# A change to a kernel

A Trainium2 kernel in raw Bass. Each change is traced through the code before it is run; then its result is given, and at the end why.

## The inputs

From the reference program:

~~~python
kernel_name = 'mk_adaln_d2_jaxref_r8_a2eda2'
~~~

The reference program's inputs, by name, type and shape:

~~~text
L0_attn_tokens: float32 [32, 256, 128]
L0_attn_norm_w: float32 [128]
L0_attn_Wq: float32 [128, 1024]
L0_attn_Wkv: float32 [128, 1024]
L0_attn_Wout: float32 [512, 128]
L0_attn_q_gamma: float32 [16, 64]
L0_attn_k_gamma: float32 [8, 64]
L0_ffn_gate_w: float32 [16, 128]
L0_ffn_bias_e: float32 [16]
L0_ffn_up_w: float32 [16, 64, 128]
L0_ffn_down_w: float32 [16, 128, 64]
L0_ffn_shared_up: float32 [256, 128]
L0_ffn_shared_down: float32 [128, 256]
L0_c: float32 [32, 128]
L0_wmod: float32 [128, 768]
L1_attn_W_DQ: float32 [128, 32]
L1_attn_W_UQ: float32 [32, 128]
L1_attn_W_QR: float32 [32, 64]
L1_attn_W_DKV: float32 [128, 32]
L1_attn_W_UK: float32 [32, 128]
L1_attn_W_UV: float32 [32, 128]
L1_attn_W_KR: float32 [128, 4]
L1_attn_W_O: float32 [128, 128]
L1_ffn_w1_w: float32 [512, 128]
L1_ffn_w1_s: float32 [512]
L1_ffn_w2_w: float32 [512, 128]
L1_ffn_w2_s: float32 [512]
L1_ffn_h1_w: float32 [512, 512]
L1_ffn_h1_s: float32 [512]
L1_ffn_h2_w: float32 [512, 512]
L1_ffn_h2_s: float32 [512]
L1_ffn_w3_w: float32 [128, 512]
L1_ffn_w3_s: float32 [128]
L1_c: float32 [32, 128]
L1_wmod: float32 [128, 768]
~~~

## The kernel

This version passes the check below. Parts that the changes do not touch are left out, as marked.

~~~python
from contextlib import ExitStack
import numpy as np
import concourse.bass as bass
from concourse import mybir
F32 = mybir.dt.float32
F16 = mybir.dt.float16
I32 = mybir.dt.int32
ALU = mybir.AluOpType
ACT = mybir.ActivationFunctionType
AX = mybir.AxisListType
P = 128
B, N, D = 32, 256, 128
TT = N // P
TILES = B * TT
LN_EPS = 1e-5
QH, KH, DH = 16, 8, 64
G2 = QH // KH
HPG = 4
GROUPS = QH // HPG
QW, KW = QH * DH, KH * DH
# ... lines 21 to 30 left out
BANK = 512
class Weights:
    def __init__(self, nc, ctx, name, **tensors):
        self.tensors = {key: ctx.enter_context(nc.sbuf_tensor(f"{name}_{key}", list(shape), F32))
                        for key, shape in tensors.items()}
        self.s_loaded = ctx.enter_context(nc.semaphore(name + "_loaded"))
    def __getitem__(self, key):
        return self.tensors[key]
def tensors(nc, ctx, name, dt=F32, **shapes):
    return {key: ctx.enter_context(nc.sbuf_tensor(f"{name}_{key}", list(shape), dt)) for key, shape in shapes.items()}
X_LOADS = 8
class Core:
    def __init__(self, nc, ctx):
        def sb(name, shape, dt=F32):
            return ctx.enter_context(nc.sbuf_tensor(name, shape, dt))
# ... lines 46 to 54 left out
        self.mod = sb("mod", [P, 2, 6, B])
        self.id32 = sb("id32", [P, P])
        self.id16 = sb("id16", [P, P], F16)
RSQRT_MAGIC = float(0x5F3759DF)
def ln_scales(dve, c, s_ln, at, tiles):
    r, s, a, b = (x[:, tiles] for x in (c.rs, c.var, c.tmp, c.half))
    dve.tensor_scalar(s, c.mv[:, tiles, 1], LN_EPS, None, ALU.add).then_inc(s_ln, 1)
    dve.wait_ge(s_ln, at + 1)
    dve.tensor_scalar(r.bitcast(I32), s.bitcast(I32), -0.5, RSQRT_MAGIC, ALU.mult, ALU.add).then_inc(s_ln, 1)
    dve.wait_ge(s_ln, at + 2)
    dve.tensor_tensor(a, r, r, ALU.mult).then_inc(s_ln, 1)
    dve.wait_ge(s_ln, at + 3)
    dve.tensor_tensor(a, a, s, ALU.mult).then_inc(s_ln, 1)
    dve.wait_ge(s_ln, at + 4)
    dve.scalar_tensor_tensor(b, a, -10.0 / 3.0, a, ALU.add, ALU.mult).then_inc(s_ln, 1)
    dve.wait_ge(s_ln, at + 5)
    dve.scalar_tensor_tensor(r, b, 5.0, r, ALU.add, ALU.mult).then_inc(s_ln, 1)
    dve.wait_ge(s_ln, at + 6)
    dve.tensor_tensor(a, r, s, ALU.mult).then_inc(s_ln, 1)
    dve.wait_ge(s_ln, at + 7)
    dve.scalar_tensor_tensor(b, a, -0.375 * 0.0703125, r, ALU.mult, ALU.mult).then_inc(s_ln, 1)
    dve.wait_ge(s_ln, at + 8)
    dve.scalar_tensor_tensor(r, b, 0.5625, r, ALU.add, ALU.mult).then_inc(s_ln, 1)
    dve.wait_ge(s_ln, at + 9)
LN_STEPS = 9
def normalise(dve, c, out, tile):
    return dve.tensor_scalar(out, c.x[:, tile, :], c.mv[:, tile, 0:1], c.rs[:, tile:tile + 1],
                             ALU.subtract, ALU.mult)
def keep_busy(pe, c, bank, turns):
    for _ in range(turns):
        pe.transpose(bank[:, 0:P], c.id32[:, :], c.id32[:, :])
ADD_STEPS = 3
# ... lines 87 to 102 left out
def setup(nc, c, ins, weights):
    with ExitStack() as ctx:
        def sb(name, shape, dt=F32):
            return ctx.enter_context(nc.sbuf_tensor(name, shape, dt))
        def sem(name):
            return ctx.enter_context(nc.semaphore("su_" + name))
# ... lines 109 to 121 left out
        s_in, s_prep = sem("in"), sem("prep")
        block = ctx.enter_context(nc.Block())
        @block.sync
        def _(sp):
# ... lines 126 to 130 left out
            attention0_load_first(sp, weights, ins, s_first)
            attention0_load(sp, weights, ins)
            sp.wait_ge(s_prep, 2)
            sp.dma_start(weights["by_sample"], weights["rows"][:, :, :]).then_inc(weights.s_loaded, 16)
            load_x(sp, c, ins, 1)
        @block.gpsimd
# ... lines 137 to 142 stand in the diff
                                 base=0, pattern=[[-1, P]], channel_multiplier=1).then_inc(s_id, 1)
        @block.scalar
        def _(act):
            for l in range(2):
                act.wait_ge(s_c[l], 16)
                act.activation(sg[l][:, :], cin[l][:, :], ACT.Exp, scale=-1.0).then_inc(s_exp, 1)
            act.wait_ge(s_first, 16 * ATTENTION0_FIRST)
            act.activation(weights["wq"][:, :], weights["wq"][:, :], ACT.Copy, scale=weights["nw"][:, 0:1]).then_inc(s_prep, 1)
            act.wait_ge(s_cT, 2)
            act.activation(weights["rows"][:, :, :].rearrange("b a d -> b (a d)"), psw[0:B, D:3 * D], ACT.Copy).then_inc(s_prep, 1)
            act.activation(weights["wkv"][:, :], weights["wkv"][:, :], ACT.Copy, scale=weights["nw"][:, 0:1]).then_inc(s_prep, 1)
# ... lines 154 to 174 left out
        def _(dve):
# ... lines 176 to 199 left out
            out = c.mod[:, :, :, :].rearrange("p l (h j) b -> p l h j b", h=2)
            dve.tensor_copy(out[:, :, :, 0, :], got[:, :, :, 0, :])
            dve.tensor_scalar(out[:, :, :, 1, :], got[:, :, :, 1, :], 1.0, None, ALU.add)
# ... lines 203 to 207 left out
            dve.wait_ge(s_gate, 2)
            dve.tensor_scalar(mag[:, :, :, :], mag[:, :, :, :], 0.25, None, ALU.max).then_inc(s_gate, 1)
# ... lines 210 to 220 stand in the diff
    sp.dma_start(w["nw"][:, :], ins["L0_attn_norm_w"].rearrange("(p a) -> p a", a=1)).then_inc(done, 16)
    sp.dma_start(w["wq"][:, :], ins["L0_attn_Wq"]).then_inc(done, 16)
    sp.dma_start(w["wkv"][:, :], ins["L0_attn_Wkv"]).then_inc(done, 16)
def attention0_load(sp, w, ins):
    sp.dma_start(w["gam"][:, 0:QW],
                 ins["L0_attn_q_gamma"].rearrange("h d -> (h d)").partition_broadcast(P)).then_inc(w.s_loaded, 16)
    sp.dma_start(w["gk"][:, :],
                 ins["L0_attn_k_gamma"].rearrange("h d -> (h d)").partition_broadcast(P)).then_inc(w.s_loaded, 16)
    sp.dma_start(w["wo"][:, :, :], ins["L0_attn_Wout"].rearrange("(j p) n -> p j n", p=P)).then_inc(w.s_loaded, 16)
def attention0(nc, c, weights, later, following):
    with ExitStack() as ctx:
        def sb(name, shape, dt=F32):
            return ctx.enter_context(nc.sbuf_tensor(name, shape, dt))
        def sem(name):
            return ctx.enter_context(nc.semaphore('a_' + name))
        wq, wkv, wo, gam, gk = (weights[key] for key in ('wq', 'wkv', 'wo', 'gam', 'gk'))
        QK = QW + KW
        VW = DH + 2
        heads = QH + KH
        MS = TT * heads
        LN = MS + TT
        SC = HPG * (N + P)
        PAIRS = KH
        qp, kp = sb('qp', [P, TT, QH, 2 * DH], F16), sb('kp', [P, TT, KH, 2 * DH], F16)
# ... lines 245 to 252 stand in the diff
        sq = sb('sq', [P, QK])
        qg = [sb(f'qg{k}', [P, TT, QK]) for k in range(2)]
# ... lines 255 to 260 left out
        rl = [sb(f'rl{k}', [P, TT, G2]) for k in range(2)]
        on = [sb(f'on{k}', [P, TT, G2, DH]) for k in range(2)]
        as_ = sb('as', [P, TT, KW])
        at = sb('at', [P, KW // P, N])
        og = sb('og', [D, N])
        pS = ctx.enter_context(nc.psum_tensor('a_pS', [P, 3 * BANK], F32))
        pO = [ctx.enter_context(nc.psum_tensor(f'a_pO{k}', [P, BANK], F32)) for k in range(2)]
        pW = [ctx.enter_context(nc.psum_tensor(f'a_pW{k}', [P, BANK], F32)) for k in range(3)]
# ... lines 269 to 272 left out
        s_prep, s_gam, s_ls, s_ln, s_turned, s_taken = (sem(x) for x in ('prep', 'gam', 'ls', 'ln', 'turned', 'taken'))
        s_xn, s_hm, s_xT, s_hT, s_ms, s_msv = (sem(x) for x in ('xn', 'hm', 'xT', 'hT', 'ms', 'msv'))
        s_mb = [sem(f'mb{k}') for k in range(3)]
# ... lines 276 to 281 left out
        s_aT, s_at, s_o, s_og, s_oT, s_st = (sem(x) for x in ('aT', 'at', 'o', 'og', 'oT', 'st'))
        block = ctx.enter_context(nc.Block())
        def sp_load_rows(sp, n):
            if n >= 3:
                sp.wait_ge(s_hm, 2 * (n - 2))
            sp.dma_start(mb[n % 3][:, :, :].rearrange('p a d -> p (a d)'),
                         by_sample[n].rearrange('a d -> (a d)').partition_broadcast(P)).then_inc(s_mb[n % 3], 16)
# ... lines 289 to 295 stand in the diff
                if n >= 2:
                    sp.wait_ge(s_sc, 4 * (n - 1))
                sp.wait_ge(s_ks, 2 * n + 2)
                sp.dma_start(k2[k][0:DH, :, :], k1[k][DH:P, :, :]).then_inc(s_k2, 16)
                sp.dma_start(k2[k][DH:P, :, :], k1[k][0:DH, :, :]).then_inc(s_k2, 16)
                if n + 3 < B:
# ... lines 302 to 307 stand in the diff
                pe.wait_ge(s_qg, 6 * n - 2)
            for t in range(TT):
                last = pe.transpose(pW[1][:, t * P:(t + 1) * P], hm[:, t, :], c.id32[:, :])
            last.then_inc(s_xT, 1)
# ... lines 312 to 443 left out
        def pe_turn_following(pe, m):
            if m == 0:
                pe.wait_ge(following.s_loaded, 16 * MOE_LOADS)
                pe.wait_ge(s_th, 4 * B)
            if m >= 3:
                pe.wait_ge(s_taken, m - 2)
            moe_turn(pe, c, following, m, pS[:, m % 3 * BANK:(m % 3 + 1) * BANK]).then_inc(s_turned, 1)
        def pe_out_back(pe, n):
            pe.wait_ge(s_og, n + 1)
            for t in range(TT):
                last = pe.transpose(pW[2][:, t * P:(t + 1) * P], og[:, t * P:(t + 1) * P], c.id32[:, :])
# ... lines 455 to 461 stand in the diff
                if 0 <= n - 1 < B:
                    if n == B:
# ... lines 464 to 518 left out
                if n == -1:
                    keep_busy(pe, c, pS, 8)
# ... lines 521 to 526 left out
                if 0 <= n + 2 < B:
                    pe_project_qk(pe, n + 2, 3)
# ... lines 529 to 539 stand in the diff
            if step == 0:
                dve.wait_ge(c.s_x[(n + 2) // SAMPLES_OF_LOAD], 16)
                if n >= 1:
                    dve.wait_ge(s_ln, 4 * n - 2)
                for t in range(TT):
                    last = dve.bn_stats(st[:, t, :], c.x[:, (n + 2) * TT + t, :])
            elif step == 1:
                if n >= 1:
                    dve.wait_ge(s_ln, 4 * n)
                dve.wait_ge(s_ln, 4 * n + 1)
                for t in range(TT):
                    last = dve.bn_aggr(ag[:, t, :], st[:, t, :])
            elif step == 2:
                dve.wait_ge(s_ln, 4 * n + 2)
                if n >= 2:
                    dve.wait_ge(s_f, 9 * n - 9)
                last = dve.tensor_scalar(ss[n % 2][:, LN:], ag[:, 0:TT, 1], LN_EPS, None, ALU.add)
            else:
# ... lines 558 to 563 stand in the diff
                dve.wait_ge(s_ln, 4 * (n - 2) + 4)
            if n >= 1:
                dve.wait_ge(s_hm, 2 * n - 1)
            for t in range(TT):
                tile = n * TT + t
                scale = c.rs[:, tile:tile + 1] if n < 2 else rr[:, LN + t:LN + t + 1]
                last = dve.tensor_scalar(xn[:, t, :], c.x[:, tile, :], c.mv[:, tile, 0:1], scale, ALU.subtract, ALU.mult)
            last.then_inc(s_xn, 1)
        def dve_mean_square(dve, n):
            dve.wait_ge(s_ms, TT * (n + 1))
# ... lines 574 to 586 left out
        def dve_sums(dve, n, t):
# ... lines 588 to 590 left out
            dve.tensor_reduce(ss[n % 2][:, t * heads:(t + 1) * heads], sq[:, :].rearrange('p (h d) -> p h d', d=DH), AX.X, ALU.add).then_inc(s_ss, 1)
        def dve_factors(dve, n, part):
            base = 9 * n
            s, r, a, b = (x[:, :] for x in (ss[n % 2], rr, t1, t2))
            if part == 0:
                dve.wait_ge(s_ss, 2 * n + 2)
                dve.wait_ge(s_msv, n + 1)
                dve.wait_ge(s_ln, min(4 * n + 3, 4 * (B - 2)))
                if n >= 1:
# ... lines 600 to 606 stand in the diff
                dve.wait_ge(s_f, base + 2)
                dve.tensor_tensor(a, a, s, ALU.mult).then_inc(s_f, 1)
                dve.wait_ge(s_f, base + 3)
                dve.scalar_tensor_tensor(b, a, -10.0 / 3.0, a, ALU.add, ALU.mult).then_inc(s_f, 1)
            else:
                dve.wait_ge(s_f, base + 4)
                dve.scalar_tensor_tensor(r, b, 5.0, r, ALU.add, ALU.mult).then_inc(s_f, 1)
# ... lines 614 to 637 left out
        def lower(eng, n, u, t, done):
            eng.wait_ge(s_hi, 4 * n + 2 * u + t + 1)
            to, x = ((kp, qg[n % 2][:, t, QW:]), (qp, qg[n % 2][:, t, 0:QW]))[u]
            eng.tensor_tensor(to[:, t, :, DH:2 * DH], x.rearrange('p (h d) -> p h d', d=DH), to[:, t, :, 0:DH], ALU.subtract).then_inc(done, 1)
        def dve_take_q(dve, n, i):
# ... lines 643 to 647 left out
            dve.tensor_copy(out, pW[QT_BANK[i]][:, :].bitcast(F16).rearrange('p (h i) -> p h i', i=P)).then_inc(s_qs, 1)
        def dve_add(dve, n):
            dve.wait_ge(s_oT, n + 1)
            add_to_x(dve, c, s_st, n, TT, pW[2][:, 0:N])
        def dve_measure(dve, n, step):
# ... lines 653 to 658 stand in the diff
                    dve_sums(dve, n + 1, 1)
# ... lines 660 to 684 left out
                if 0 <= n + 1 < B:
# ... lines 686 to 692 stand in the diff
                if 0 <= n + 2 < B:
# ... lines 694 to 847 left out
        def gp_sum(gp, n, p):
            gp.wait_ge(s_on, 8 * n + p + 1)
            if p == 0 and n >= 1:
                gp.wait_ge(s_aT, 2 * n)
# ... lines 852 to 879 stand in the diff
                if 0 <= n - 1 < B:
# ... lines 881 to 892 left out
                if 0 <= n + 1 < B:
# ... lines 894 to 900 stand in the diff
                    gp_sum(gp, n, 4)
                    gp_sum(gp, n, 5)
MOE_LOADS = 6
def moe_weights(nc, ctx):
    RT, ST = E * EI // P, SI // P
    return Weights(nc, ctx, "b", un=(P, RT + ST, D), dn=(D, (RT + ST) * P), gn=(E, D), bias=(P, E),
                   gT=(D, 32))
def moe_load(sp, w, ins):
    RT = E * EI // P
    sp.dma_start(w["un"][:, 0:RT, :],
                 ins["L0_ffn_up_w"].rearrange("e i d -> (e i) d").rearrange("(t p) d -> p t d", p=P)).then_inc(w.s_loaded, 16)
    sp.dma_start(w["un"][:, RT:, :], ins["L0_ffn_shared_up"].rearrange("(t p) d -> p t d", p=P)).then_inc(w.s_loaded, 16)
# ... lines 913 to 929 left out
        last = pe.transpose(bank[:, at:at + P], blocks[:, at:at + P], c.id32[:, :])
# ... lines 931 to 934 left out
def moe(nc, c, weights, ahead, halve, following, products, halves, s_halved):
    with ExitStack() as ctx:
        def sb(name, shape, dt=F32):
            return ctx.enter_context(nc.sbuf_tensor('b_' + name, shape, dt))
        def sem(name):
            return ctx.enter_context(nc.semaphore('b_' + name))
        S2, SQ = 2, 32
        RUNS = B // S2
        T4, W = (S2 * TT, S2 * N)
# ... lines 944 to 948 left out
        uT, dT, gT, bias = (weights[key] for key in ('un', 'dn', 'gT', 'bias'))
        lt4 = sb('lt4', [P, NG, NG])
        xn = sb('xn', [P, T4, D])
# ... lines 952 to 964 left out
        by_expert = nc.dram_tensor('b_by_expert', (E, T4, P), F32, kind='Internal').ap()
        r, q, a = ([sb(f'{x}{k}', [P, W]) for k in range(4)] for x in ('r', 'q', 'a'))
        og = sb('og', [D, W])
        pX, pR, pD, pB = (ctx.enter_context(nc.psum_tensor('b_p' + x, [P, BANK], F32)) for x in 'XRDB')
        pU = [ctx.enter_context(nc.psum_tensor(f'b_pU{k}', [P, BANK], F32)) for k in range(4)]
        s_k, s_km, s_ln = (sem(x) for x in ('k', 'km', 'ln'))
        s_xn, s_xT, s_hT, s_lg, s_ex, s_rt, s_cT, s_cd = (
            sem(x) for x in ('xn', 'xT', 'hT', 'lg', 'ex', 'rt', 'cT', 'cd'))
        s_cw = [sem(f'cw{k}') for k in range(2)]
        s_up, s_r, s_sq, s_a, s_dn = (sem(x) for x in ('up', 'r', 'sq', 'a', 'dn'))
        s_og, s_oT, s_st = (sem(x) for x in ('og', 'oT', 'st'))
# ... lines 976 to 978 left out
        def _(sp):
            for n in range(RUNS):
# ... lines 981 to 989 left out
                rows = by_expert.rearrange('(k j y) t i -> k y j (t i)', k=2, y=2)
# ... lines 991 to 1245 left out
        def act_modulate_following(act):
            act.wait_ge(s_xT, RUNS + 1)
            for m in range(S2):
                act.activation(products[f'hT{m}'][:, :], pX[:, m * N:(m + 1) * N], ACT.Identity, scale=c.mod[:, 1, 1, m:m + 1], bias=c.mod[:, 1, 0, m:m + 1])
# ... lines 1250 to 1346 left out
HW = 32
# ... lines 1348 to 1377 left out
    for j, key in enumerate(("dq", "dkv")):
        last = pe.transpose(bank[0:LAT, j * P:(j + 1) * P], w[key][:, :], c.id32[:, :])
# ... lines 1380 to 1385 left out
        last = pe.matmul(bank[:, j * HD:j * HD + cols], products["dT"][:, a, :], w["up"][:, j * HD:j * HD + cols], start=True, stop=True)
    return last
def attention1_take(act, products, bank, s):
    HD = H1 * DC
    wv = products["wv"]
    wq, wk = (products[key][:, :, :].rearrange("p (g s) w -> p s g w", s=HPG) for key in ("wq", "wk"))
# ... lines 1392 to 1399 left out
def attention1_spread(gp, w, products):
    for j in range(DR // 2):
# ... lines 1402 to 1408 stand in the diff
        def sem(name):
            return ctx.enter_context(nc.semaphore('c_' + name))
        HD = H1 * DC
        VW = 32
        MADE, TAKES = 2, MLP_TURNS - 3
        groups = H1 // HPG
        lim = float(CLIP / np.sqrt(np.float32(DQ)))
        most, least = (float(np.float32(np.exp(lim))), float(np.float32(np.exp(-lim))))
        wo, tab = weights['wo'], weights['tab']
        wq, wk, wv = (products[key] for key in ('wq', 'wk', 'wv'))
        xn, hT = sb('xn', [P, TT, D]), [products[f'hT{k}'] for k in range(2)]
# ... lines 1420 to 1429 left out
        pS = ctx.enter_context(nc.psum_tensor('c_pS', [P, HPG, BANK], F32))
        pA, pB, pC, pD = (ctx.enter_context(nc.psum_tensor('c_p' + x, [P, BANK], F32)) for x in 'ABCD')
        s_turned, s_taken, s_z, s_ln = (sem(x) for x in ('turned', 'taken', 'z', 'ln'))
        s_xn, s_xT, s_hT, s_qk, s_ev, s_v, s_va = (sem(x) for x in ('xn', 'xT', 'hT', 'qk', 'ev', 'v', 'va'))
        s_sc, s_ex, s_cl, s_mk, s_pv, s_vu = (sem(x) for x in ('sc', 'ex', 'cl', 'mk', 'pv', 'vu'))
        s_vT, s_rl, s_nm, s_at, s_o, s_og, s_st = (sem(x) for x in ('vT', 'rl', 'nm', 'at', 'o', 'og', 'st'))
# ... lines 1436 to 1473 left out
        def pe_scores(pe, n, g):
# ... lines 1475 to 1479 left out
            for keys in range(TT):
                out = slice(keys * N, keys * N + N - keys * P)
                for hh in range(HPG):
                    rows = slice(hh * HW, (hh + 1) * HW)
# ... lines 1484 to 1486 left out
        def pe_weighted_values(pe, n, half):
# ... lines 1488 to 1491 left out
            for j in range(2):
                g = 2 * half + j
                pe.wait_ge(s_mk, 4 * n + g + 1)
                for keys in range(TT):
                    for hh in range(HPG):
                        last = pe.matmul(pC[hh * VW:(hh + 1) * VW, j * N + keys * P:(j + 1) * N], va[n % 3][:, keys, hh * groups + g, :],
# ... lines 1498 to 1503 stand in the diff
                pe.wait_ge(s_og, n)
            for t in range(TT):
                last = pe.matmul(pD[:, t * P:(t + 1) * P], at[:, t * P:(t + 1) * P], wo[:, :], start=True, stop=True)
            last.then_inc(s_o, 1)
        def pe_turn_gates(pe):
            pe.transpose(pC[0:B, 0:D], c.mod[:, 1, 2, :], c.id32[:, :]).then_inc(s_gT, 1)
        def pe_turn_following(pe, m):
            mlp_turn(pe, c, following, m, pS[:, m % HPG, :].bitcast(F16)).then_inc(s_turned, 1)
        @block.tensor
        def _(pe):
            pe_turn_gates(pe)
            for n in range(-2, B + 2):
                if 0 <= n < B:
# ... lines 1517 to 1524 stand in the diff
                    pe_scores(pe, n, 1)
                if 0 <= n - 1 < B:
                    pe_weighted_values(pe, n - 1, 1)
                if MADE <= n + 2 < B:
                    pe_front(pe, n + 2)
                if n == -1:
# ... lines 1531 to 1536 stand in the diff
                if n == -1:
# ... lines 1538 to 1544 left out
        def dve_front(dve, n):
            if n > MADE:
                dve.wait_ge(s_xT, n - MADE)
# ... lines 1548 to 1553 stand in the diff
                dve.wait_ge(s_sc, 4 * n - 4 + g + 1)
            dve.tensor_tensor(qk[:, g, :], (pA, pB)[g % 2][:, :], tab[:, :], ALU.mult).then_inc(s_ev, 1)
# ... lines 1556 to 1559 left out
        def dve_turn_values(dve, n, half):
# ... lines 1561 to 1563 left out
            these = slice(2 * half, 2 * half + 2)
# ... lines 1565 to 1596 left out
        def dve_take_following(dve, m):
            dve.wait_ge(s_turned, m - MLP_TURNS + TAKES + 1)
            to = mlp_turned(following, m)
            dve.tensor_copy(to, pS[:, m % HPG, :].bitcast(F16)[:, 0:to.shape[1]]).then_inc(s_taken, 1)
        @block.vector
        def _(dve):
            for n in range(-2, B + 2):
# ... lines 1604 to 1609 left out
                if MADE <= n + 2 < B:
# ... lines 1611 to 1616 stand in the diff
                    dve_take_following(dve, 3)
                if 0 <= n < B:
# ... lines 1619 to 1624 stand in the diff
                    dve_take_heads(dve, n + 1, 1)
# ... lines 1626 to 1640 left out
                if 0 <= n - 1 < B:
# ... lines 1642 to 1655 stand in the diff
                act.wait_ge(s_pv, 2 * n - 2 + g // 2 + 1)
            act.activation(pr[g][:, :, :], pS[:, :, 0:N + P], ACT.Exp, scale=float(1.0 / np.sqrt(np.float32(DQ)))).then_inc(s_ex, 1)
# ... lines 1658 to 1674 left out
        def _(act):
            act_take_gates(act)
            for n in range(-2, B + 2):
# ... lines 1678 to 1683 left out
                if MADE <= n + 2 < B:
# ... lines 1685 to 1687 left out
                if 0 <= n < B:
# ... lines 1689 to 1694 stand in the diff
                part = pr[g][:, :, at_:at_ + P]
# ... lines 1696 to 1711 left out
MLP_TURNS = 6
def mlp_weights(nc, ctx):
    HT = HID // P
# ... lines 1715 to 1720 left out
    for key in ("w1", "w2", "h1", "h2"):
# ... lines 1722 to 1726 left out
def mlp_halve(act, w, m, s_halved):
    if m == 0:
        act.wait_ge(w.s_loaded, 16 * MLP_LOADS)
    if m < 8:
        key, o = ("h1", "h2")[m // 4], m % 4
        act.activation(w[key + "16"][:, o, :], w[key][:, o, :], ACT.Copy).then_inc(s_halved, 1)
    elif m < 10:
        key = ("w1", "w2")[m - 8]
# ... lines 1735 to 1737 left out
def mlp_turn(pe, c, w, m, bank):
    HT = HID // P
    if m < 4:
        blocks = [w[("h116", "h216")[m // 2]][:, o, i * P:(i + 1) * P] for i in range(m % 2 * 2, m % 2 * 2 + 2) for o in range(HT)]
    elif m == 4:
        blocks = [w[key][:, j, :] for key in ("w116", "w216") for j in range(HT)]
# ... lines 1744 to 1746 left out
        last = pe.transpose(bank[:, k * P:(k + 1) * P], block, c.id16[:, :])
    return last
def mlp_turned(w, m):
# ... lines 1750 to 1756 stand in the diff
        def sem(name):
            return ctx.enter_context(nc.semaphore('d_' + name))
        S2 = 2
        RUNS = B // S2
        T4, W = (S2 * TT, S2 * N)
        HT = HID // P
        wave = [[(i, o) for o in range(HT) for i in range(HT) if max(i, o) == w] for w in range(HT)]
        wave[-1].sort(key=lambda x: (x[1], x[0]))
        w12T, w3T, h1T, h2T = (weights[key] for key in ('w12T', 'w3T', 'h1T', 'h2T'))
        sc = {'w1': weights['w1s'], 'w2': weights['w2s'], 'h1': weights['h1s'], 'h2': weights['h2s']}
# ... lines 1767 to 1774 stand in the diff
        og = sb('og', [D, W])
        pH = [ctx.enter_context(nc.psum_tensor(f'd_pH{k}', [P, BANK], F32)) for k in range(HT)]
        pA, pB, pD, pX = (ctx.enter_context(nc.psum_tensor('d_p' + x, [P, BANK], F32)) for x in 'ABDX')
        s_c, s_cs, s_ln = (sem(x) for x in ('c', 'cs', 'ln'))
        s_xn, s_xT, s_hf, s_hh, s_hx = (sem(x) for x in ('xn', 'xT', 'hf', 'hh', 'hx'))
        s_in, s_ib, s_th, s_gf, s_uf, s_uh, s_a1 = (sem(x) for x in ('in', 'ib', 'th', 'gf', 'uf', 'uh', 'a1'))
        s_m2, s_g2, s_h2, s_a2, s_m3, s_g3, s_h3, s_a3 = (sem(x) for x in ('m2', 'g2', 'h2', 'a2', 'm3', 'g3', 'h3', 'a3'))
        s_o, s_og, s_oT, s_st, s_out = (sem(x) for x in ('o', 'og', 'oT', 'st', 'out'))
# ... lines 1783 to 1785 left out
        def _(sp):
            for n in range(RUNS):
                sp.wait_ge(s_st, n + 1)
# ... lines 1789 to 1803 stand in the diff
            for part in range(2):
                last = pe.matmul(out[:, :], w12T[:, half, j * P:(j + 1) * P], hx[:, part, :], start=part == 0, stop=part == 1)
            last.then_inc(done, 1)
        def pe_hidden(pe, n, layer, w, first=0, end=HT * HT):
            weights, a, have, done = ((h1T, a1, s_a1, s_m2), (h2T, a2, s_a2, s_m3))[layer]
# ... lines 1809 to 1823 left out
        def pe_out(pe, n, i):
# ... lines 1825 to 1830 left out
            if i == HT - 1:
# ... lines 1832 to 1838 stand in the diff
        @block.tensor
        def _(pe):
            for n in range(-3, RUNS + 1):
# ... lines 1842 to 1855 left out
                if 0 <= n < RUNS:
# ... lines 1857 to 1866 stand in the diff
                    pe_first(pe, n + 1, 2, 0)
# ... lines 1868 to 1874 stand in the diff
                if 0 <= n + 1 < RUNS:
# ... lines 1876 to 1880 left out
                if 0 <= n < RUNS:
# ... lines 1882 to 1897 stand in the diff
            dve.tensor_tensor(lo, x, hi, ALU.subtract).then_inc(done, 1)
        def dve_gated(dve, n, j):
            dve.wait_ge(s_th, 4 * n + j + 1)
            dve.scalar_tensor_tensor(gf[j % 2][:, :], th[:, :], 1.0, pA[:, :], ALU.add, ALU.mult).then_inc(s_gf, 1)
# ... lines 1902 to 1904 left out
            dve.wait_ge(s_ib, 4 * n + j + 1)
            dve.scalar_tensor_tensor(uf[j % 2][:, :], gf[j % 2][:, :], s12[:, j:j + 1], pB[:, :], ALU.mult, ALU.mult).then_inc(s_uf, 1)
        def dve_parts(dve, n, layer, o):
# ... lines 1908 to 1914 left out
            split(dve, n, a[:, o, 0, :], a[:, o, 1, :], ge[o % 3][:, :], mid, 4 * n + o + 1, done)
        def dve_gated_low(dve, n, j):
            dve.wait_ge(s_uh, 4 * n + j + 1)
            dve.tensor_tensor(a1[:, j, 1, :], uf[j % 2][:, :], a1[:, j, 0, :], ALU.subtract).then_inc(s_a1, 1)
        def dve_add(dve, n):
            dve.wait_ge(s_oT, n + 1)
            xt = c.x[:, n * T4:(n + 1) * T4, :]
            dve.tensor_tensor(xt, xt, pX[:, :].rearrange('p (t d) -> p t d', t=T4), ALU.add).then_inc(s_st, 1)
        def dve_second(dve, n, o):
            dve_parts(dve, n, 0, o)
        def dve_third(dve, n, o):
# ... lines 1926 to 1932 stand in the diff
            dve.tensor_tensor(s12[:, :], s1h[:, :], sc['w2'][:, :], ALU.mult).then_inc(s_cs, 1)
            dve.wait_ge(s_cs, 2)
            dve.tensor_scalar(gate[:, :], c.mod[:, 1, 5, :], sc3[:, 0:1], None, ALU.mult).then_inc(s_c, 1)
            dve.wait_ge(s_c, 1)
# ... lines 1937 to 1943 stand in the diff
                    dve_second(dve, n, 1)
# ... lines 1945 to 1951 left out
                if 0 <= n + 1 < RUNS:
                    dve_gated(dve, n + 1, 1)
# ... lines 1954 to 1961 stand in the diff
                    dve_gated_low(dve, n + 1, 1)
# ... lines 1963 to 1969 left out
                if 0 <= n + 1 < RUNS:
# ... lines 1971 to 1981 stand in the diff
        def act_gate(act, n):
# ... lines 1983 to 1985 left out
            for m in range(S2):
                last = act.activation(og[:, m * N:(m + 1) * N], pD[:, m * N:(m + 1) * N], ACT.Copy, scale=gate[:, n * S2 + m:n * S2 + m + 1])
# ... lines 1988 to 1999 left out
        def act_gelu(act, n, layer, o):
            made, done, key = ((s_m2, s_g2, 'h1'), (s_m3, s_g3, 'h2'))[layer]
# ... lines 2002 to 2020 left out
        def act_third(act, n, o):
# ... lines 2022 to 2028 stand in the diff
                    act_hi(act, n, 3)
# ... lines 2030 to 2052 left out
                if 0 <= n < RUNS:
                    act_third(act, n, 3)
# ... lines 2055 to 2061 stand in the diff
def build(nc, ins, out):
    with ExitStack() as ctx:
        c = Core(nc, ctx)
        w0, w1, w2 = attention0_weights(nc, ctx), moe_weights(nc, ctx), attention1_weights(nc, ctx)
        s_halved = ctx.enter_context(nc.semaphore("d_halved"))
        def later(sp):
# ... lines 2068 to 2070 left out
            attention1_load(sp, w2, ins)
        setup(nc, c, ins, w0)
# ... lines 2073 to 2080 stand in the diff
    from concourse.bass_utils import run_bass_kernel_spmd as _run
    nc = _bacc.Bacc("TRN2", target_bir_lowering=False, num_devices=1)
# ... lines 2083 to 2091 left out
~~~

## The check

Each version is built for the chip and then run in the instruction-level simulator with its race detector on. The run must end, and the outputs must be finite and agree with the reference within bounds. A version can fail by a data race, a semaphore race, a deadlock, NaN or inf, wrong values, a read of memory that it has not written, or a refusal by the build. The simulator fills memory that was never written with NaN and refuses most reads of bytes that still belong to an earlier tile. The race detector takes semaphore waits and drains, with what follows from them, as order. Queue order serves between TensorE's matmuls and transposes, except in the row-tile case below; on another engine it does not order a compute instruction's write after an earlier compute instruction's read, whatever the distance. It also counts as data races, when nothing orders them, two engines on one PSUM bank and 32-partition quadrant, reads included; two matmuls from different row tiles of one tiling mode into one bank and quadrant; and two Pool instructions in which different Q7 cores both read or both write the same 16 partitions, the cores being counted from each operand's start partition. A wait on an engine's compute instruction covers its earlier compute instructions. Most reads of SBUF or PSUM bytes last written under another tensor's name are refused, padding included.

## Change 1, to the kernel above

~~~diff
--- before.py
+++ after.py
@@ -137,6 +137,7 @@
         def _(gp):
             gp.memset(c.id32[:, :], 0.0).then_inc(s_id, 1)
             gp.memset(c.id16[:, :], 0.0).then_inc(s_id, 1)
+            gp.memset(weights["one"][:, :], 1.0)
             gp.wait_ge(s_id, 2)
             for m in (c.id32, c.id16):
                 gp.affine_select(out=m[:, :], in_=m[:, :], compare_op=ALU.not_equal, fill=1.0,
@@ -210,11 +211,13 @@
             dve.wait_ge(s_gate, 3)
             dve.scalar_tensor_tensor(out[:, :, :, 2, :], sgn[:, :, :, :], -1.0, mag[:, :, :, :],
                                      ALU.add, ALU.mult).then_inc(s_gate, 1)
+            for t in range(TT):
+                normalise(dve, c, weights["xn"][:, t, :], t)
             dve.wait_ge(s_gate, 4)
 ATTENTION0_FIRST, ATTENTION0_LOADS = 3, 4
 def attention0_weights(nc, ctx):
     w = Weights(nc, ctx, "a", wq=(D, QW), wkv=(D, 2 * KW), wo=(P, KW // P, D), nw=(D, 1), gam=(P, QW + KW),
-                gk=(P, KW), rows=(B, 2, D))
+                gk=(P, KW), rows=(B, 2, D), xn=(P, TT, D), one=(1, P))
     w.tensors.update(by_sample=nc.dram_tensor("a_by_sample", (B, 2, D), F32, kind="Internal").ap())
     return w
 def attention0_load_first(sp, w, ins, done):
@@ -245,8 +248,8 @@
         qs = [sb(f'qs{k}', [P, QH, N], F16) for k in range(2)]
         k1 = [sb(f'k1{k}', [P, KH, N], F16) for k in range(2)]
         k2 = [sb(f'k2{k}', [P, KH, N], F16) for k in range(2)]
-        ones = sb('ones', [P, 1])
-        xn, hm, hsq = sb('xn', [P, TT, D]), sb('hm', [P, TT, D]), sb('hsq', [P, D])
+        xn, one, rows = (weights[key] for key in ('xn', 'one', 'rows'))
+        hm, hsq = sb('hm', [P, TT, D]), sb('hsq', [P, D])
         msum, by_sample = sb('msum', [P, TT]), weights['by_sample']
         mb = [sb(f'mb{k}', [P, 2, D]) for k in range(3)]
         hT = [sb(f'hT{k}', [D, N]) for k in range(2)]
@@ -289,7 +292,7 @@
         @block.sync
         def _(sp):
             sp.wait_ge(weights.s_loaded, 16 * ATTENTION0_LOADS)
-            for n in range(3):
+            for n in range(1, 3):
                 sp_load_rows(sp, n)
             for n in range(B):
                 k = n % 2
@@ -302,6 +305,8 @@
                     sp_load_rows(sp, n + 3)
                 if n == 1:
                     later(sp)
+        def pe_spread_first_rows(pe):
+            pe.matmul(pW[2][:, 0:2 * D], one[:, :], rows[0:1, :, :].rearrange('b a d -> b (a d)'), start=True, stop=True).then_inc(s_mb[0], 16)
         def pe_transpose_x(pe, n):
             pe.wait_ge(s_hm, 2 * n + 2)
             if n >= 1:
@@ -455,7 +460,8 @@
             last.then_inc(s_oT, 1)
         @block.tensor
         def _(pe):
-            pe.wait_ge(s_prep, 3)
+            pe_spread_first_rows(pe)
+            pe.wait_ge(s_prep, 2)
             for n in range(-3, B + 1):
                 if 0 <= n < B:
                     pe_scores(pe, n, 0)
@@ -529,11 +535,11 @@
                     pe_project_qk(pe, n + 2, 4)
                     pe_project_qk(pe, n + 2, 5)
                 if n < -1:
-                    keep_busy(pe, c, pS, (8, 18)[n + 3])
+                    keep_busy(pe, c, pS, (5, 2)[n + 3])
                 if 0 <= n + 3 < B:
                     pe_transpose_x(pe, n + 3)
                 if n < -1:
-                    keep_busy(pe, c, pS, 10)
+                    keep_busy(pe, c, pS, (4, 7)[n + 3])
         def dve_ln(dve, n, step):
             if n + 2 >= B:
                 return
@@ -558,6 +564,20 @@
                 dve.wait_ge(s_ln, 4 * n + 2)
                 last = dve.tensor_copy(c.mv[:, (n + 2) * TT:(n + 3) * TT, :], ag[:, 0:TT, :])
             last.then_inc(s_ln, 1)
+        def dve_modulate_first(dve):
+            dve.wait_ge(s_mb[0], 16)
+            scale, shift = (pW[2][:, a * D:(a + 1) * D].unsqueeze(1).broadcast_to((P, TT, D)) for a in (1, 0))
+            dve.tensor_tensor(hm[:, :, :], xn[:, :, :], scale, ALU.mult).then_inc(s_hm, 1)
+            dve.wait_ge(s_hm, 1)
+            dve.tensor_tensor(hm[:, :, :], hm[:, :, :], shift, ALU.add).then_inc(s_hm, 1)
+        def dve_gammas(dve):
+            dve.wait_ge(weights.s_loaded, 16 * ATTENTION0_LOADS)
+            dve.tensor_scalar(gam[:, 0:QW], gam[:, 0:QW], 1.0, float(DH) ** 0.5, ALU.add, ALU.mult).then_inc(s_gam, 1)
+            dve.tensor_scalar(gk[:, :], gk[:, :], 1.0, None, ALU.add).then_inc(s_gam, 1)
+            dve.wait_ge(s_gam, 3)
+            gq = gam[:, 0:QW].rearrange('p (h g d) -> p h g d', g=G2, d=DH)
+            for g in range(G2):
+                dve.tensor_tensor(gq[:, :, g, :], gq[:, :, g, :], gk[:, :].rearrange('p (h d) -> p h d', d=DH), ALU.mult).then_inc(s_gam, 1)
         def dve_normalise(dve, n):
             if n >= 2:
                 dve.wait_ge(s_f, 9 * (n - 2) + 8)
@@ -600,7 +620,7 @@
                     dve.wait_ge(s_va, 2 * n)
                     dve.wait_ge(s_qn, 2 * n)
                 if n >= 0:
-                    dve.wait_ge(s_xn, min(n + 2, B))
+                    dve.wait_ge(s_xn, min(n + 1, B - 1))
                 dve.tensor_scalar(r.bitcast(I32), s.bitcast(I32), -0.5, RSQRT_MAGIC, ALU.mult, ALU.add).then_inc(s_f, 1)
                 dve.wait_ge(s_f, base + 1)
                 dve.tensor_tensor(a, r, r, ALU.mult).then_inc(s_f, 1)
@@ -653,6 +673,8 @@
             measure(dve, c, s_st, n, TT, step)
         @block.vector
         def _(dve):
+            dve_modulate_first(dve)
+            dve_gammas(dve)
             for n in range(-3, B + 1):
                 if 0 <= n + 1 < B:
                     dve_gain(dve, n + 1, 5)
@@ -686,7 +708,7 @@
                     dve_norm(dve, n + 1, 1)
                 if 0 <= n < B:
                     dve_outputs(dve, n, 1)
-                if 0 <= n + 3 < B:
+                if 1 <= n + 3 < B:
                     dve_normalise(dve, n + 3)
                 if 0 <= n + 1 < B:
                     lower(dve, n + 1, 0, 0, s_lo)
@@ -852,28 +874,19 @@
             o = on[p % 2]
             gp.tensor_tensor(as_[:, :, p * DH:(p + 1) * DH], o[:, :, 0, :], o[:, :, 1, :], ALU.add).then_inc(s_as, 1)
         def gp_modulate(gp, n):
-            gp.wait_ge(s_xn, n + 1)
+            gp.wait_ge(s_xn, n)
             gp.wait_ge(s_mb[n % 3], 16 * (n // 3 + 1))
-            if n >= 1:
-                gp.wait_ge(s_xT, n)
-                gp.wait_ge(s_ms, TT * n)
+            gp.wait_ge(s_xT, n)
+            gp.wait_ge(s_ms, TT * n)
             scale, shift = (mb[n % 3][:, a, :].unsqueeze(1).broadcast_to((P, TT, D)) for a in (1, 0))
             gp.tensor_tensor(hm[:, :, :], xn[:, :, :], scale, ALU.mult).then_inc(s_hm, 1)
             gp.wait_ge(s_hm, 2 * n + 1)
             gp.tensor_tensor(hm[:, :, :], hm[:, :, :], shift, ALU.add).then_inc(s_hm, 1)
         @block.gpsimd
         def _(gp):
-            gp.memset(ones[:, :], 1.0 / D).then_inc(s_prep, 1)
             for v in va:
                 gp.memset(v[:, :, :, DH:VW], 1.0).then_inc(s_prep, 1)
-            gp.wait_ge(weights.s_loaded, 16 * ATTENTION0_LOADS)
-            gp.tensor_scalar(gam[:, 0:QW], gam[:, 0:QW], 1.0, float(DH) ** 0.5, ALU.add, ALU.mult).then_inc(s_gam, 1)
-            gp.tensor_scalar(gk[:, :], gk[:, :], 1.0, None, ALU.add).then_inc(s_gam, 1)
             gp.memset(gam[:, QW:], float(DH) ** 0.5).then_inc(s_gam, 1)
-            gp.wait_ge(s_gam, 3)
-            gq = gam[:, 0:QW].rearrange('p (h g d) -> p h g d', g=G2, d=DH)
-            for g in range(G2):
-                gp.tensor_tensor(gq[:, :, g, :], gq[:, :, g, :], gk[:, :].rearrange('p (h d) -> p h d', d=DH), ALU.mult).then_inc(s_gam, 1)
             for n in range(-3, B + 1):
                 if 0 <= n < B:
                     gp_mask(gp, n, 0)
@@ -894,7 +907,7 @@
                     lower(gp, n + 1, 1, 1, s_ql)
                 if 0 <= n < B:
                     gp_sum(gp, n, 3)
-                if 0 <= n + 3 < B:
+                if 1 <= n + 3 < B:
                     gp_modulate(gp, n + 3)
                 if 0 <= n < B:
                     gp_mask(gp, n, 3)
@@ -1402,7 +1415,7 @@
         for e in range(2):
             at = DC + 8 * j + e
             gp.tensor_copy(products["wk"][:, :, at:at + 7:2], w["kr"][:, 2 * j + e:2 * j + e + 1].unsqueeze(1).broadcast_to((P, H1, 4)))
-def attention1(nc, c, weights, products, following):
+def attention1(nc, c, weights, products, following, front):
     with ExitStack() as ctx:
         def sb(name, shape, dt=F32):
             return ctx.enter_context(nc.sbuf_tensor('c_' + name, shape, dt))
@@ -1498,6 +1511,12 @@
                                          pr[g][:, hh, keys * N:keys * N + N - keys * P], start=keys == 0, stop=keys == TT - 1,
                                          skip_group_check=True)
             last.then_inc(s_pv, 1)
+        def pe_front_following(pe):
+            pe.wait_ge(s_xn, B - MADE + 1)
+            pe.wait_ge(s_ev, 4 * B - 1)
+            for t in range(2 * TT):
+                last = pe.transpose(pA[:, t * P:(t + 1) * P], front['xn'][:, t, :], c.id32[:, :])
+            last.then_inc(s_xT, 1)
         def pe_out_project(pe, n):
             pe.wait_ge(s_at, n + 1)
             if n >= 1:
@@ -1517,8 +1536,12 @@
                     pe_scores(pe, n, 0)
                 if 0 <= n + 1 < B:
                     pe_project(pe, n + 1, 0)
+                if n == B + 1:
+                    keep_busy(pe, c, pA, 26)
                 if 0 <= n - 2 < B:
                     pe_out_project(pe, n - 2)
+                if n == B + 1:
+                    keep_busy(pe, c, pA, 20)
                 if 0 <= n + 1 < B:
                     pe_values(pe, n + 1)
                 if 0 <= n < B:
@@ -1531,6 +1554,8 @@
                     pe_turn_following(pe, 3)
                 if 0 <= n < B:
                     pe_scores(pe, n, 2)
+                if n == B - 1:
+                    pe_front_following(pe)
                 if 0 <= n + 1 < B:
                     pe_project(pe, n + 1, 1)
                     pe_project(pe, n + 1, 2)
@@ -1548,6 +1573,16 @@
             for t in range(TT):
                 last = normalise(dve, c, xn[:, t, :], n * TT + t)
             last.then_inc(s_xn, 1)
+        def dve_front_following(dve):
+            dve.wait_ge(s_ln, 2 * LN_STEPS)
+            for t in range(2 * TT):
+                last = normalise(dve, c, front['xn'][:, t, :], t)
+            last.then_inc(s_xn, 1)
+        def dve_split_following(dve):
+            dve.wait_ge(s_hT, B - MADE + 1)
+            dve.tensor_copy(front['hx'][:, 0, :], front['hf'][:, :]).then_inc(s_taken, 1)
+            dve.wait_ge(s_taken, TAKES + 1)
+            dve.tensor_tensor(front['hx'][:, 1, :], front['hf'][:, :], front['hx'][:, 0, :], ALU.subtract)
         def dve_take_heads(dve, n, g):
             dve.wait_ge(s_qk, 4 * n + g + 1)
             if n >= 1:
@@ -1611,6 +1646,8 @@
                     dve_front(dve, n + 2)
                 if 0 <= n < B:
                     dve_clip(dve, n, 0)
+                if n == B - 1:
+                    dve_front_following(dve)
                 if 0 <= n + 1 < B:
                     dve_take_heads(dve, n + 1, 0)
                 if n == -1:
@@ -1619,6 +1656,8 @@
                     dve_clip(dve, n, 1)
                 if 0 <= n - 2 < B:
                     dve_gate(dve, n - 2)
+                if n == B:
+                    dve_split_following(dve)
                 if 0 <= n - 1 < B:
                     dve_turn_values(dve, n - 1, 1)
                 if 0 <= n + 1 < B:
@@ -1642,14 +1681,20 @@
                     dve_turn_back(dve, n - 1)
                 if n == 2:
                     ln_scales(dve, c, s_ln, 0, slice(TILES - 6 * TT, TILES))
-                if n == B + 1:
-                    dve.wait_ge(s_st, ADD_STEPS * (B - 1))
-                    ln_scales(dve, c, s_ln, LN_STEPS, slice(0, TILES - TT))
+                if n == 12:
+                    dve.wait_ge(s_st, ADD_STEPS * 8)
+                    ln_scales(dve, c, s_ln, LN_STEPS, slice(0, 8 * TT))
             dve.wait_ge(s_st, ADD_STEPS * B)
         def act_modulate(act, n):
             act.wait_ge(s_xT, n - MADE + 1)
             act.wait_ge(s_qk, 4 * (n - 1))
             act.activation(hT[n % 2][:, :], pA[:, 0:N], ACT.Identity, scale=c.mod[:, 1, 1, n:n + 1], bias=c.mod[:, 1, 0, n:n + 1]).then_inc(s_hT, 1)
+        def act_modulate_following(act):
+            act.wait_ge(s_xT, B - MADE + 1)
+            for m in range(2):
+                last = act.activation(front['hf'][:, m * N:(m + 1) * N], pA[:, m * N:(m + 1) * N], ACT.Identity,
+                                      scale=c.mod[:, 1, 4, m:m + 1], bias=c.mod[:, 1, 3, m:m + 1])
+            last.then_inc(s_hT, 1)
         def act_exp(act, n, g):
             act.wait_ge(s_sc, 4 * n + g + 1)
             if n >= 1:
@@ -1689,6 +1734,9 @@
                     act_exp(act, n, 2)
                     act_exp(act, n, 3)
                     act_take_values(act, n, 0)
+                if n == B - 1:
+                    act_modulate_following(act)
+                    act.preload_act_table(ACT.Gelu)
         def gp_mask(gp, n, g):
             gp.wait_ge(s_cl, 4 * n + g + 1)
             for at_ in (0, N):
@@ -1750,7 +1798,9 @@
     if m < 4:
         return w[("h1T", "h2T")[m // 2]][:, m % 2 * 2:m % 2 * 2 + 2, :].rearrange("p i o -> p (i o)")
     return w["w12T"][:, :, :].rearrange("p a o -> p (a o)") if m == 4 else w["w3T"][:, :]
-def mlp(nc, c, weights, out):
+def mlp_front_tensors(nc, ctx):
+    return {**tensors(nc, ctx, "d", xn=(P, 2 * TT, D), hf=(D, 2 * N)), **tensors(nc, ctx, "d", F16, hx=(D, 2, 2 * N))}
+def mlp(nc, c, weights, front, out):
     with ExitStack() as ctx:
         def sb(name, shape, dt=F32):
             return ctx.enter_context(nc.sbuf_tensor('d_' + name, shape, dt))
@@ -1767,8 +1817,7 @@
         sc3 = weights['w3s']
         s12, s1h = (sb('s12', [P, HT]), sb('s1h', [P, HT]))
         gate = sb('gate', [D, B])
-        xn, hf = (sb('xn', [P, T4, D]), sb('hf', [D, W]))
-        hx = sb('hx', [D, 2, W], F16)
+        xn, hf, hx = (front[key] for key in ('xn', 'hf', 'hx'))
         th, gf, uf = (sb('th', [P, W]), [sb(f'gf{k}', [P, W]) for k in range(2)], [sb(f'uf{k}', [P, W]) for k in range(2)])
         a1, a2, a3 = (sb(x, [P, HT, 2, W], F16) for x in ('a1', 'a2', 'a3'))
         ge = [sb(f'ge{k}', [P, W]) for k in range(3)]
@@ -1789,15 +1838,15 @@
                 sp.dma_start(out_dram[:, n * T4:(n + 1) * T4, :], c.x[:, n * T4:(n + 1) * T4, :]).then_inc(s_out, 16)
             sp.wait_ge(s_out, 16 * RUNS)
         def pe_front(pe, n):
-            pe.wait_ge(s_xn, n + 1)
+            pe.wait_ge(s_xn, n)
             if n >= 3:
                 pe.wait_ge(s_st, n - 2)
             for t in range(T4):
                 last = pe.transpose(pX[:, t * P:(t + 1) * P], xn[:, t, :], c.id32[:, :])
             last.then_inc(s_xT, 1)
         def pe_first(pe, n, j, half):
-            if j == 0:
-                pe.wait_ge(s_hx, n + 1)
+            if j == 0 and n >= 1:
+                pe.wait_ge(s_hx, n)
             out, taken, done = ((pA, s_gf, s_in), (pB, s_uf, s_ib))[half]
             if n or j:
                 pe.wait_ge(taken, 4 * n + j)
@@ -1832,7 +1881,7 @@
                 last.then_inc(s_o, 1)
         def pe_back(pe, n):
             pe.wait_ge(s_og, n + 1)
-            pe.wait_ge(s_hf, min(n + 3, RUNS))
+            pe.wait_ge(s_hf, min(n + 2, RUNS - 1))
             for t in range(T4):
                 last = pe.transpose(pX[:, t * P:(t + 1) * P], og[:, t * P:(t + 1) * P], c.id32[:, :])
             last.then_inc(s_oT, 1)
@@ -1857,10 +1906,14 @@
                     pe_third(pe, n, 2, 0, 2)
                 if 0 <= n + 1 < RUNS:
                     pe_first(pe, n + 1, 1, 0)
+                if n == -1:
+                    keep_busy(pe, c, pH[0], 9)
                 if 0 <= n < RUNS:
                     pe_third(pe, n, 2, 2)
                 if 0 <= n + 1 < RUNS:
                     pe_first(pe, n + 1, 1, 1)
+                if n == -1:
+                    keep_busy(pe, c, pH[0], 9)
                 if 0 <= n < RUNS:
                     pe_third(pe, n, 3)
                 if 0 <= n + 1 < RUNS:
@@ -1868,7 +1921,7 @@
                     pe_second(pe, n + 1, 0)
                     pe_first(pe, n + 1, 2, 1)
                     pe_second(pe, n + 1, 1)
-                if 0 <= n + 2 < RUNS:
+                if 1 <= n + 2 < RUNS:
                     pe_front(pe, n + 2)
                 if 0 <= n < RUNS:
                     pe_out(pe, n, 0)
@@ -1882,16 +1935,15 @@
                     for i in range(2, HT):
                         pe_out(pe, n, i)
         def dve_front(dve, n):
-            if n >= 1:
-                dve.wait_ge(s_xT, n)
+            if n >= 2:
+                dve.wait_ge(s_xT, n - 1)
             for t in range(T4):
                 last = normalise(dve, c, xn[:, t, :], n * T4 + t)
             last.then_inc(s_xn, 1)
         def dve_split_h(dve, n):
-            dve.wait_ge(s_hf, n + 1)
-            if n >= 1:
-                dve.wait_ge(s_ib, 4 * n)
-            split(dve, n, hx[:, 0, :], hx[:, 1, :], hf[:, :], s_hh, n + 1, s_hx)
+            dve.wait_ge(s_hf, n)
+            dve.wait_ge(s_ib, 4 * n)
+            split(dve, n, hx[:, 0, :], hx[:, 1, :], hf[:, :], s_hh, n, s_hx)
         def split(dve, n, hi, lo, x, mid, at, done):
             dve.tensor_copy(hi, x).then_inc(mid, 1)
             dve.wait_ge(mid, at)
@@ -1926,7 +1978,6 @@
             dve_parts(dve, n, 1, o)
         @block.vector
         def _(dve):
-            dve_front(dve, 0)
             dve.wait_ge(weights.s_loaded, 16 * MLP_LOADS)
             dve.tensor_scalar(s1h[:, :], sc['w1'][:, :], 0.5, None, ALU.mult).then_inc(s_cs, 1)
             dve.wait_ge(s_cs, 1)
@@ -1937,7 +1988,7 @@
             for n in range(-3, RUNS + 1):
                 if 0 <= n < RUNS:
                     dve_gated_low(dve, n, 3)
-                if 0 <= n + 1 < RUNS:
+                if 1 <= n + 1 < RUNS:
                     dve_split_h(dve, n + 1)
                 if 0 <= n < RUNS:
                     dve_second(dve, n, 0)
@@ -1954,8 +2005,8 @@
                     dve_gated_low(dve, n + 1, 0)
                 if 1 <= n + 2 < RUNS:
                     dve_front(dve, n + 2)
-                if n == 2:
-                    ln_scales(dve, c, s_ln, 0, slice(TILES - TT, TILES))
+                if n == 1:
+                    ln_scales(dve, c, s_ln, 0, slice(8 * TT, TILES))
                 if 0 <= n < RUNS:
                     dve_third(dve, n, 0)
                 if 0 <= n + 1 < RUNS:
@@ -1971,11 +2022,10 @@
                     dve_gated_low(dve, n + 1, 2)
                     dve_gated(dve, n + 1, 3)
         def act_modulate(act, n):
-            if n >= 1:
-                act.wait_ge(s_hh, n)
-            if n >= 1:
-                act.wait_ge(s_hx, n)
-            act.wait_ge(s_xT, n + 1)
+            if n >= 2:
+                act.wait_ge(s_hh, n - 1)
+                act.wait_ge(s_hx, n - 1)
+            act.wait_ge(s_xT, n)
             for m in range(S2):
                 last = act.activation(hf[:, m * N:(m + 1) * N], pX[:, m * N:(m + 1) * N], ACT.Identity, scale=c.mod[:, 1, 4, n * S2 + m:n * S2 + m + 1], bias=c.mod[:, 1, 3, n * S2 + m:n * S2 + m + 1])
             last.then_inc(s_hf, 1)
@@ -2022,7 +2072,6 @@
             act_gelu(act, n, 1, o)
         @block.scalar
         def _(act):
-            act.preload_act_table(ACT.Gelu)
             act.wait_ge(s_c, 1)
             for n in range(-3, RUNS + 1):
                 if 0 <= n < RUNS:
@@ -2055,7 +2104,7 @@
                 if 0 <= n + 1 < RUNS:
                     act_hi(act, n + 1, 2)
                     act_tanh(act, n + 1, 3)
-                if 0 <= n + 2 < RUNS:
+                if 1 <= n + 2 < RUNS:
                     act_modulate(act, n + 2)
                 if 0 <= n < RUNS:
                     act_gate(act, n)
@@ -2073,8 +2122,9 @@
         attention0(nc, c, w0, later, w1)
         products, w3 = attention1_products(nc, ctx), mlp_weights(nc, ctx)
         moe(nc, c, w1, lambda sp: mlp_load(sp, w3, ins), lambda act, m: mlp_halve(act, w3, m, s_halved), w2, products, w3, s_halved)
-        attention1(nc, c, w2, products, w3)
-        mlp(nc, c, w3, out)
+        front = mlp_front_tensors(nc, ctx)
+        attention1(nc, c, w2, products, w3, front)
+        mlp(nc, c, w3, front, out)
 def kernel(**inputs):
     import numpy as _np
     import concourse.bacc as _bacc
~~~

### Trace

1. Diff in order.
- setup gp: memset of `weights["one"]`. setup DVE: two `normalise` writes into `weights["xn"]`, tiles 0 and 1, before `wait_ge(s_gate, 4)`.
- attention0 weights: `xn`, `one` added. attention0: `ones` removed; `xn`, `one`, `rows` taken from the weights.
- sp: row loads start at n=1. PE: matmul into `pW[2]`, `s_mb[0]` +16; `s_prep` wait 3 to 2; other `keep_busy` counts on `pS`.
- DVE: `dve_modulate_first`, `dve_gammas`; `s_xn` counts down by one. gp: gammas and sample 0 removed.
- attention1: PE transposes `front['xn']` into pA at n=B-1, and runs `keep_busy` on pA at n=B+1; DVE front and split of `front`; `ln_scales` at n=12 on tiles 0..15; ACT reads pA into `hf`.
- mlp: run 0 removed from front, modulate and split; `s_xn`, `s_xT`, `s_hf`, `s_hx` shift by one; `ln_scales` at n=1 on tiles 16..63; `keep_busy` on pH[0].

2. Is `s_prep` 2 reachable? Before: one increment from `ones` and the rest from `for v in va`, and 3 was reached. Without `ones`, 2 remain. This closes at `pe.wait_ge(s_prep, 2)`.

3. First rows. `one[1,128]` is the stationary operand and `rows[0:1]` gives 256 moving columns; the output is 256 fp32 columns in one bank. ACT wrote `rows` in setup under the same tensor; gp wrote `one`. DVE waits `s_mb[0]` 16, then reads a single PSUM input plus `xn`. Can PE overwrite `pW[2]` meanwhile? At n=-3 PE only runs `keep_busy` on `pS`, then `pe_transpose_x(0)` waits `s_hm` 2, which follows both DVE reads. Closed there.

4. `s_mb[0]` mixes a PE increment with DMA increments. The Trainium skill's DMA page advises a dedicated DMA semaphore that is 0 at first use, and its overview says compute semaphores step by 1. As counts: PE 16; `sp_load_rows(3)` waits `s_hm` 2, so the DMA raises it to 32 only after DVE's wait on 16; gp n=3 waits 32. No ambiguous wait follows; whether the builder minds is not shown, so a small risk remains.

5. Setup's `normalise` pair has no increment, and `wait_ge(s_gate, 4)` names an earlier instruction. The reader is in the next `nc.Block()`. The end of a block is not printed, so whether it drains decides this. The setup ACT write of `wkv` also crosses the same boundary, but lines between are left out. Open, lightly weighted.

6. attention0 counts. `normalise(1)` gives `s_xn` 1 and gp_modulate(1) waits 1; n=31 gives 31, equal to the cap `B - 1`. gp_modulate(1) waits `s_xT` 1, itself after `s_hm` 2, so its inner wait of 3 is its own increment. `normalise(1)` waits `s_hm` 1, after the multiply that read `xn`. Gammas: DVE adds 2 and gp adds 1, so the wait for 3 needs all three; two more make 5, as before. gp's memset of `gam[:, QW:]` is disjoint from the DMA into `gam[:, 0:QW]`.

7. `ln_scales` at n=12. It waits `s_st` 24, samples 0..7 measured, reachable since sample 7 finishes by n=9. It writes `rs[0:16]`, last read by `dve_front(7)` at n=5, earlier on DVE than the increments behind 24; covered. `s_ln` goes 9 to 18; `dve_front_following` waits 18. In mlp, at n=1 run 3 (tiles 12..15) has been normalised, and run 4 at n=2 needs tiles 16..19, just computed. Closed.

8. Front into pA. `s_xn`: samples 2..31 give 30, following gives 31 = `B - MADE + 1`. `s_ev` 127 is the take of (31, g=2), the last printed pA take. PE writes four blocks to pA and raises `s_xT` to 31. ACT, at its n=31, runs `act_exp(31,3)`, `act_take_values(31,0)`, then `act_modulate_following`, which reads all of pA and raises `s_hT` to 31.

9. What orders `keep_busy(pe, c, pA, 26)` at n=33 after that read? It writes pA[:, 0:128], all four quadrants, read by the m=0 activation. PE waits on nothing that names `s_hT` 31 in printed lines. DVE's `dve_split_following` waits on it at DVE n=32, so an indirect path would need a PE wait on later DVE or ACT work.

10. PE's waits between the front and n=33. At n=32, `pe_out_project(30)` waits `s_at` 31 and `s_og` 30. DVE's `dve_turn_back(30)` stands at DVE n=31 and `dve_gate(29)` at n=31, both before the split. Then `pe_weighted_values(31, 1)` waits `s_mk` up to 128, the mask after `act_exp(31,3)`, which precedes the following read on ACT. At n=33 no scores or projection run, and `keep_busy` comes before `pe_out_project(31)`, whose wait `s_at` 32 would have supplied the order through DVE n=32.

11. Could left-out waits in `pe_weighted_values` close it? Freeing pC for half 1 needs the take of half 0, `act_take_values(31,0)`, which is again before the following read. The next DVE work after the split, `dve_turn_values(31,1)`, needs `s_pv` of half 1 itself, so PE cannot wait for it there. No plausible hidden wait in that place reaches past the ACT read, though lines are unseen.

12. So PE's write to pA and ACT's read of pA appear unordered: same bytes, same bank and quadrants. The Trainium skill's PSUM page calls a TensorE write against a ScalarE read of one bank and quadrant a collision. The second `keep_busy` of 20 follows `s_at` 32 and is harmless.

13. mlp counts. pe_front(1) waits `s_xn` 1; act_modulate(1) waits `s_xT` 1; split(1) waits `s_hf` 1 and `s_ib` 4; the last is 15 = `RUNS - 1`. `pe_first(0)` needs no wait because `hx` was made in attention1, whose final `s_st` wait covers the unsignalled low half. `keep_busy` on pH[0] at n=-1 precedes `pe_second(0,0)` on PE. Space growth is about 7.5 KiB with no formable total.

14. Ranking: the pA write at n=33 against `act_modulate_following` is the firmest fault and needs no special input. The block edge in step 5 and the mixed semaphore in step 4 are only possible. Expected: a reported data race on pA late in attention1.

Verdict before the run: it fails with a data race (chance of passing: 35 in 100).

### Result

The version failed with a data race.

~~~text
PsumBankConflict: PSUM bank conflict (core 0): PE WRITE(c_pA) and the earlier Activation READ(c_pA) both use PSUM bank 4, partitions 0-31, and nothing orders them: the earlier instruction is Activation instruction #1606 and engine PE is only synchronized with Activation instructions through #1604.
Prior Instruction I-24668 : ACT Activation out=[dt.float32@d_hf_set+256:[[512, 128], [1, 256]]] in=[dt.float32@c_pA_set+256:[[512, 128], [1, 256]], dt.float32@mod_set+289:[[384, 128], [1, 1]], dt.float32@mod_set+321:[[384, 128], [1, 1]], 0] func=ActivationFunctionType.Identity  update:S[c_hT]++1
Current Instruction I-22320 :  PE Matmult out=[dt.float32@c_pA_set:[[512, 128], [1, 128]]] in=[dt.float32@id32_set:[[128, 128], [1, 128]], dt.float32@id32_set:[[128, 128], [1, 128]]] start_tensor_calc=True stop_tensor_calc=True is_transpose=True tile_size=(128, 128) tile_position=(0, 0) 
~~~

## Trying a fix

Steps 9 to 12 found it: Activation instruction #1606 is the m=1 read of `c_pA` in `act_modulate_following`, and PE, synchronized only through #1604, writes `c_pA` in the added `keep_busy(pe, c, pA, 26)`. PE needs a wait on that read's `s_hT` increment first.

~~~diff
--- before.py
+++ after.py
@@ -1538,4 +1538,5 @@
                     pe_project(pe, n + 1, 0)
                 if n == B + 1:
+                    pe.wait_ge(s_hT, B - MADE + 1)
                     keep_busy(pe, c, pA, 26)
                 if 0 <= n - 2 < B:
~~~

`s_hT` gets 30 increments for samples 2 to 31 and one from `act_modulate_following`, so 31 covers both reads of `pA`. The wait cannot deadlock: that activation needs only the `s_xT` increment PE gives at n = B - 1. No tensor grows. The remaining risk is a second fault hidden behind this one: the unsignalled `normalise` pair at the end of setup was already passed, which leaves the shifted counts of `mlp`; recounted, they hold. Chance of passing: 86 in 100.

The patched version passed the check.

The patched version passed, which confirms that this wait closes the reported race; it was not run on a chip. The patch cures the fault and keeps both fillers and their bank. It gives up the overlap of the 26 transposes with `act_modulate_following`. The forecast's "needs only the `s_xT` increment" is too narrow: ACT first runs `act_exp(31, 3)`, which waits for `s_sc` 128. No other printed place needs the same wait.

## Why change 1 failed

The rule is that two engines may not touch one PSUM bank and 32-partition quadrant without order, even on different bytes. It comes from the message and the Trainium skill's PSUM page. Before the change, the printed code had neither the activation on pA at n=B-1 nor a PE write to pA at n=B+1. On a chip an overlap raises PSUM_COLLISION with wrong reads, and an early write can replace values meant for `hf`.

The trace in hindsight. Steps 9 and 10 decided it, and the run of the patched version bears them out. The trace picked the m=0 read and the message names m=1; both are unordered. Step 10 leaned on hidden bodies for who raises `s_at`, and step 11 guessed at unseen waits in `pe_weighted_values`; the message does not name who raises `s_at`, but it shows that no PE wait before the reported write covers the following read. The patched version keeps the block edge of step 5 and the mixed `s_mb[0]` of step 4, so the check accepts them; neither is shown on a chip.

To carry over. When filler matmuls are added to a PSUM bank that a change also gives a new reader on another engine, find the PE wait ahead of the filler that covers, directly or through another engine, that reader's last read before the filler. Count the whole bank and quadrant, not only the columns the filler writes.
